# A change to a kernel

A Trainium2 kernel in Tile. Each change is traced through the code before it is run; then its result is given, and at the end why.

## The inputs

From the reference program:

~~~python
kernel_name = 'mk_recurrent_d1_jaxref_r4_6f8e87'
~~~

The reference program's inputs, by name, type and shape:

~~~text
L0_attn_x: float32 [4, 512, 512]
L0_attn_w_qkv: float32 [512, 1536]
L0_attn_w_out: float32 [512, 512]
L0_attn_q_gamma: float32 [32]
L0_attn_k_gamma: float32 [32]
L0_ffn_wq_gate: int32 [1408, 512]
L0_ffn_s_gate: float32 [1408]
L0_ffn_wq_up: int32 [1408, 512]
L0_ffn_s_up: float32 [1408]
L0_ffn_wq_down: int32 [512, 1408]
L0_ffn_s_down: float32 [512]
~~~

## The kernel

This version passes the check below. Parts that the changes do not touch are left out, as marked.

~~~python
from contextlib import ExitStack
import numpy as np
import concourse.bass as bass
import concourse.tile as tile
from concourse import mybir
from concourse.bass import ts
from concourse.masks import make_identity
from concourse._compat import with_exitstack
F32 = mybir.dt.float32
F32R = mybir.dt.float32r
U32 = mybir.dt.uint32
I32 = mybir.dt.int32
AF = mybir.ActivationFunctionType
ALU = mybir.AluOpType
AX = mybir.AxisListType
PSUM = bass.MemoryType.PSUM
P = 128
B, N, D = 4, 512, 512
NH, HD = 16, 32
HID = 1408
NT = N // P
NC = D // P
NF = HID // P
HPG = P // HD
LN_EPS = 1e-5
RMS_EPS = 1e-6
THETA = 10000.0
ZERO_POINT = 128.0
BIG = 1e30
EXACT_MAX = 4096.0
def rope_table():
    exponent = np.arange(0, HD, 2, dtype=np.float32) / np.float32(HD)
    inv_freq = np.float32(1.0) / np.float32(THETA) ** exponent
    freqs = np.arange(N, dtype=np.float32)[:, None] * inv_freq[None, :]
    emb = np.concatenate((freqs, freqs), axis=-1)
    sign = np.where(np.arange(HD) < HD // 2, -1.0, 1.0).astype(np.float32)
    k = np.stack((np.cos(emb), np.sin(emb) * sign), axis=1)
    q = k * np.float32(-1.0 / np.sqrt(HD))
    return np.ascontiguousarray(np.stack((q, k), axis=1).astype(np.float32))
@with_exitstack
def interleaved(
    ctx: ExitStack,
    tc: tile.TileContext,
    x: bass.AP,
    w_qkv: bass.AP,
    w_out: bass.AP,
    q_gamma: bass.AP,
    k_gamma: bass.AP,
    wq_gate: bass.AP,
    s_gate: bass.AP,
    wq_up: bass.AP,
    s_up: bass.AP,
    wq_down: bass.AP,
    s_down: bass.AP,
    rope: bass.AP,
    out: bass.AP,
    wide: bass.AP,
):
    nc = tc.nc
    xf = x.rearrange("b t d -> (b t) d")
# ... lines 61 to 70 stand in the diff
    ps_v = ctx.enter_context(tc.tile_pool(name="ps_v", bufs=1, space=PSUM))
    ps_d = ctx.enter_context(tc.tile_pool(name="ps_d", bufs=1, space=PSUM))
    ctx.enter_context(tc.manual_schedule())
    def work(name):
        return wk.tile([P, N], F32, tag="wk", name=name)
    def bank_a(name):
        return ps_a.tile([P, 512], F32, tag="a", name=name)
    def bank_t(name):
# ... lines 79 to 84 stand in the diff
            xt = xp.tile([P, D], F32, tag="x", name=f"x_{b}_{t}")
            nc.sync.dma_start(xt, xf[ts(b * NT + t, P), :])
# ... lines 87 to 98 stand in the diff
        nc.scalar.dma_start(gam[:, i, 1, half:HD], g[0:half].partition_broadcast(P))
    tab = const.tile([P, NT, 2, 2, HD], F32, name="tab")
    nc.scalar.dma_start(tab, rope.rearrange("(t p) a c d -> p t a c d", p=P))
    srow = work("srow")
    at = 0
    for s in (s_gate, s_up):
        n = s.shape[0] // P
        nc.scalar.dma_start(srow[at : at + n, 0:P], s.rearrange("(c p) -> c p", p=P))
# ... lines 107 to 116 stand in the diff
        out=mask,
        in_=mask,
        compare_op=ALU.is_ge,
        fill=BIG,
        base=N - P,
        pattern=[[-1, N]],
        channel_multiplier=1,
    )
    wout = const.tile([P, NC, D], F32, name="wout")
    wgT = const.tile([P, NC, HID], F32R, name="wgT")
    wuT = const.tile([P, NC, HID], F32R, name="wuT")
    wdT = const.tile([P, NF, D], F32R, name="wdT")
    scales = const.tile([P, 2 * NF], F32, name="scales")
    def prepare_scales():
        tp = bank_t("sps")
        nc.tensor.transpose(tp[:, 0:at], srow[0:at, 0:P], ident[0:at, 0:at])
        nc.vector.tensor_copy(scales, tp[:, 0:at])
    def prepare_table():
        tab_f = tab.rearrange("p t a c d -> p t (a c d)")
        gam_f = gam.rearrange("p a c d -> p (a c d)")
        nc.vector.tensor_tensor(
# ... lines 138 to 193 stand in the diff
        nc.vector.tensor_reduce(row, largest, AX.X, ALU.max)
        tp = bank_t("largest_t")
# ... lines 196 to 208 stand in the diff
            st = small.tile([P, nc.vector.BN_STATS_DIM], F32, tag="st", name=f"st_{b}_{t}")
# ... lines 210 to 225 stand in the diff
        tp3 = tp.rearrange("p (c r) -> p c r", r=P)
# ... lines 227 to 299 stand in the diff
                bank = bank_a(f"sc_{self.id}_{j}")
# ... lines 301 to 308 stand in the diff
                self.banks.append(bank)
# ... lines 310 to 317 stand in the diff
                    in0=self.banks[j][:, : self.keys],
                    in1=mask[:, N - self.keys :],
                    scale=1.0,
                    scalar=3.0e38,
                    op0=ALU.add,
                    op1=ALU.min,
                    accum_out=least,
                )
                nc.scalar.activation(
                    pr,
                    pr,
                    AF.Exp,
                    bias=least,
                    scale=-1.0,
                    accum_out=self.sums[:, self.t, j : j + 1],
                )
                self.probs.append(pr)
        def turn(self, n, scalar):
            tp = bank_t(f"pt_{self.id}_{n}")
            pT = ptp.tile([P, N], F32, tag="pT", name=f"pT_{self.id}_{n}")
            for i in range(self.per):
                for k in range(self.t + 1):
                    nc.tensor.transpose(
                        tp[:, ts(i * (self.t + 1) + k, P)],
                        self.probs[n * self.per + i][:, ts(k, P)],
# ... lines 343 to 365 stand in the diff
                    )
        def spread_sums(self):
            nc.vector.reciprocal(self.sums, self.sums)
            self.spread = work(f"spread_{self.id}")
            nc.gpsimd.tensor_copy(
                heads(self.spread),
                self.sums.rearrange("p t j -> p (t j)")
                .unsqueeze(2)
                .to_broadcast([P, NT * HPG, HD]),
            )
        def divide(self):
            tp = bank_t(f"rt_{self.id}")
            for t in range(NT):
# ... lines 379 to 389 stand in the diff
            bank = bank_a(f"h{i}_{b}_{f}")
            for c in range(NC):
                for a in (xh, xl):
                    nc.tensor.matmul(
                        bank,
                        lhsT=w[:, c, ts(f, P)],
                        rhs=a[:, c, :],
                        start=(c == 0 and a is xh),
                        stop=(c == NC - 1 and a is xl),
# ... lines 399 to 412 stand in the diff
            for a in range(2):
                nc.tensor.matmul(
                    bank,
                    lhsT=h[:, i, a, ts(t, P)],
                    rhs=wdT[:, f, :],
                    start=(i == 0 and a == 0),
                    stop=(f == fs[-1] and a == 1),
                )
        def add():
            at = acc[:, t, :]
            if g == 0:
                nc.vector.tensor_copy(at, bank)
            else:
                nc.vector.tensor_tensor(at, bank, at, ALU.add)
            if g == NC - 1:
                nc.gpsimd.tensor_tensor(at, at, sdown, ALU.mult)
        return add
    def gate_all(b):
        for t in range(NT):
            nc.scalar.activation(acc[:, t, :], acc[:, t, :], AF.Silu)
    def project_out(b, t):
        xr = xp.tile([P, D], F32, tag="x", name=f"xr_{b}_{t}")
        nc.sync.dma_start(xr, xf[ts(b * NT + t, P), :])
        bank = bank_a(f"so_{b}_{t}")
# ... lines 437 to 443 stand in the diff
            )
        o = work(f"o_{b}_{t}")
# ... lines 446 to 575 stand in the diff
    last.divide()
    for t in range(NT):
        project_out(B - 1, t)
@with_exitstack
def in_float32(
    ctx: ExitStack,
    tc: tile.TileContext,
    x: bass.AP,
    w_qkv: bass.AP,
    w_out: bass.AP,
    q_gamma: bass.AP,
    k_gamma: bass.AP,
    wq_gate: bass.AP,
    s_gate: bass.AP,
    wq_up: bass.AP,
    s_up: bass.AP,
    wq_down: bass.AP,
    s_down: bass.AP,
    rope: bass.AP,
    out: bass.AP,
):
    nc = tc.nc
    xf = x.rearrange("b t d -> (b t) d")
    of = out.rearrange("b t d -> (b t) d")
    const = ctx.enter_context(tc.tile_pool(name="const", bufs=1))
    xp = ctx.enter_context(tc.tile_pool(name="xp", bufs=2 * NT))
    xtp = ctx.enter_context(tc.tile_pool(name="xtp", bufs=1))
    seq = ctx.enter_context(tc.tile_pool(name="seq", bufs=4))
    pp = ctx.enter_context(tc.tile_pool(name="pp", bufs=6))
    ptp = ctx.enter_context(tc.tile_pool(name="ptp", bufs=6))
    wk = ctx.enter_context(tc.tile_pool(name="wk", bufs=8))
    small = ctx.enter_context(tc.tile_pool(name="small", bufs=4))
    ps_acc = ctx.enter_context(tc.tile_pool(name="ps_acc", bufs=4, space=PSUM))
    ps_mm = ctx.enter_context(tc.tile_pool(name="ps_mm", bufs=3, space=PSUM))
    ps_pv = ctx.enter_context(tc.tile_pool(name="ps_pv", bufs=1, space=PSUM))
    def work(name, dtype=F32):
        return wk.tile([P, N], dtype, tag="wk", name=name)
# ... lines 613 to 617 left out
    def evacuate(dst, src):
        copies[0] += 1
        if copies[0] % 2:
            nc.vector.tensor_copy(dst, src)
        else:
            nc.scalar.copy(dst, src)
    def load_x(b):
        tiles = []
        for t in range(NT):
            xt = xp.tile([P, D], F32, tag="x", name=f"x_{b}_{t}")
            nc.sync.dma_start(xt, xf[ts(b * NT + t, P), :])
            tiles.append(xt)
        return tiles
    ident = const.tile([P, P], F32, name="ident")
    make_identity(nc, ident)
    x_next = load_x(0)
    wqkv = const.tile([P, NC, 3 * D], F32, name="wqkv")
    for c in range(NC):
        nc.sync.dma_start(wqkv[:, c, :], w_qkv[ts(c, P), :])
    mask = const.tile([P, N], F32, name="mask")
    nc.gpsimd.memset(mask, 0.0)
    nc.gpsimd.affine_select(
# ... lines 640 to 643 left out
        base=N - P,
        pattern=[[-1, N]],
        channel_multiplier=1,
    )
    gam = const.tile([P, 2, 2, HD], F32, name="gam")
    half = HD // 2
    for i, g in enumerate((q_gamma, k_gamma)):
        nc.sync.dma_start(gam[:, i, 0, :], g.partition_broadcast(P))
        nc.sync.dma_start(gam[:, i, 1, 0:half], g[half:HD].partition_broadcast(P))
        nc.sync.dma_start(gam[:, i, 1, half:HD], g[0:half].partition_broadcast(P))
    tab = const.tile([P, NT, 2, 2, HD], F32, name="tab")
    nc.sync.dma_start(tab, rope.rearrange("(t p) a c d -> p t a c d", p=P))
    tab_f = tab.rearrange("p t a c d -> p t (a c d)")
    gam_f = gam.rearrange("p a c d -> p (a c d)")
    nc.vector.tensor_tensor(
        tab_f, tab_f, gam_f.unsqueeze(1).to_broadcast([P, NT, 4 * HD]), ALU.mult
    )
    wout = const.tile([P, NC, D], F32, name="wout")
    nc.sync.dma_start(wout, w_out.rearrange("(c p) m -> p c m", p=P))
    scales = const.tile([P, 2 * NF + NC], F32, name="scales")
    srow = work("srow")
    at = 0
    for s in (s_gate, s_up, s_down):
        n = s.shape[0] // P
# ... lines 668 to 670 left out
    nc.tensor.transpose(sps[:, 0:at], srow[0:at, 0:P], ident[0:at, 0:at])
    nc.vector.tensor_copy(scales, sps[:, 0:at])
    wgT = const.tile([P, NC, HID], F32, name="wgT")
    wuT = const.tile([P, NC, HID], F32, name="wuT")
    wdT = const.tile([P, NF, D], F32, name="wdT")
    def prepare(src, scale, n, dst, name):
        raw = work(f"raw_{name}", I32)
        nc.sync.dma_start(raw[:, : n * P], src)
        wf = work(f"wf_{name}")
        nc.vector.tensor_scalar(
            wf[:, : n * P], raw[:, : n * P], -ZERO_POINT, scale, ALU.add, ALU.mult
        )
        tp = mm_bank(f"wt_{name}")
        for c in range(n):
            nc.tensor.transpose(tp[:, ts(c, P)], wf[:, ts(c, P)], ident)
        tp3 = tp[:, : n * P].rearrange("p (c r) -> p c r", r=P)
        evacuate(dst, tp3)
    def preparations():
        for i, (src, dst) in enumerate(((wq_gate, wgT), (wq_up, wuT))):
            for f in range(NF):
                col = i * NF + f
                yield (src[ts(f, P), :], scales[:, col : col + 1], NC, dst[:, :, ts(f, P)], f"{i}_{f}")
        for m in range(NC):
            for f in range(0, NF, 4):
                n = min(4, NF - f)
                col = 2 * NF + m
                yield (
                    wq_down[ts(m, P), f * P : (f + n) * P],
                    scales[:, col : col + 1],
                    n,
                    wdT[:, f : f + n, ts(m, P)],
                    f"2_{m}_{f}",
                )
    todo = list(preparations())
    def normalise(b, x_tiles):
        xnT = xtp.tile([P, NC, N], F32, tag="xnT", name=f"xnT_{b}")
        mv = small.tile([P, NT, 2], F32, tag="mv", name=f"mv_{b}")
        for t in range(NT):
            st = small.tile([P, nc.vector.BN_STATS_DIM], F32, tag="st", name=f"st_{b}_{t}")
            nc.vector.bn_stats(st, x_tiles[t])
            nc.vector.bn_aggr(mv[:, t, :], st)
        rstd = small.tile([P, NT], F32, tag="ln_rstd", name=f"ln_rstd_{b}")
        nc.vector.tensor_scalar_add(rstd, mv[:, :, 1], LN_EPS)
        nc.scalar.sqrt(rstd, rstd)
        nc.vector.reciprocal(rstd, rstd)
        for t in range(NT):
            xn = work(f"xn_{b}_{t}")
            nc.vector.tensor_scalar(
                xn, x_tiles[t], mv[:, t, 0:1], rstd[:, t : t + 1], ALU.subtract, ALU.mult
            )
            tp = mm_bank(f"xnt_{b}_{t}")
            for c in range(NC):
                nc.tensor.transpose(tp[:, ts(c, P)], xn[:, ts(c, P)], ident)
            tp3 = tp.rearrange("p (c r) -> p c r", r=P)
            evacuate(xnT[:, :, ts(t, P)], tp3)
        return xnT
    def project_qkv(b, xnT):
        qT = seq.tile([P, NC, N], F32, tag="seq", name=f"qT_{b}")
        kT = seq.tile([P, NC, N], F32, tag="seq", name=f"kT_{b}")
        v = seq.tile([P, NT, D], F32, tag="seq", name=f"v_{b}")
        def rotated(t):
            banks = []
            for i in range(3):
                bank = acc_bank(f"qk_{b}_{t}_{i}") if i < 2 else mm_bank(f"v_{b}_{t}")
                for c in range(NC):
                    nc.tensor.matmul(
                        bank,
# ... lines 738 to 744 left out
            ss = small.tile([P, 2, NH], F32, tag="ss", name=f"ss_{b}_{t}")
            for i in range(2):
                sq = work(f"sq_{b}_{t}_{i}")
# ... lines 748 to 754 left out
            res = []
            for i in range(2):
# ... lines 757 to 764 left out
                qc = work(f"qc_{b}_{t}_{i}")
                qc3 = qc.rearrange("p (h d) -> p h d", d=HD)
                cos = tab[:, t, i, 0, :].unsqueeze(1).to_broadcast([P, NH, HD])
                nc.gpsimd.tensor_tensor(qc3, qn3, cos, ALU.mult)
                qs = work(f"qs_{b}_{t}_{i}")
                qs3 = qs.rearrange("p (h d) -> p h d", d=HD)
                for lo, hi in ((0, half), (half, 0)):
                    sin = tab[:, t, i, 1, lo : lo + half].unsqueeze(1)
# ... lines 773 to 781 left out
        def turn(t, pair):
            for i, dst in enumerate((qT, kT)):
                tp = mm_bank(f"qkt_{b}_{t}_{i}")
                for g in range(NC):
                    nc.tensor.transpose(tp[:, ts(g, P)], pair[i][:, ts(g, P)], ident)
                evacuate(dst[:, :, ts(t, P)], tp.rearrange("p (g r) -> p g r", r=P))
        before = None
        for t in range(NT):
            pair = rotated(t)
            if before is not None:
                turn(*before)
            before = (t, pair)
        turn(*before)
        return qT, kT, v
    def attention(b, qT, kT, v, between):
        oT = seq.tile([P, NC, N], F32, tag="seq", name=f"oT_{b}")
        sums, pvs = {}, {}
        def scores(g, t):
            if t == 0:
                sums[g] = small.tile([P, NT, HPG], F32, tag="sums", name=f"sums_{b}_{g}")
            keys = (t + 1) * P
            banks = []
            for j in range(HPG):
                bank = acc_bank(f"sc_{b}_{g}_{t}_{j}")
                rows = slice(j * HD, (j + 1) * HD)
                nc.tensor.matmul(
                    bank[:, :keys],
                    lhsT=qT[rows, g, ts(t, P)],
                    rhs=kT[rows, g, :keys],
                    start=True,
                    stop=True,
                )
                banks.append(bank)
            least = small.tile([P, HPG], F32, tag="least", name=f"least_{b}_{g}_{t}")
            probs = []
            for j in range(HPG):
                pr = pp.tile([P, N], F32, tag="pr", name=f"pr_{b}_{g}_{t}_{j}")
                nc.vector.tensor_tensor_reduce(
                    out=pr[:, :keys],
                    in0=banks[j][:, :keys],
                    in1=mask[:, N - keys :],
                    scale=1.0,
                    scalar=3.0e38,
                    op0=ALU.add,
                    op1=ALU.min,
                    accum_out=least[:, j : j + 1],
                )
                nc.scalar.activation(
                    pr[:, :keys],
                    pr[:, :keys],
                    AF.Exp,
                    bias=least[:, j : j + 1],
                    scale=-1.0,
                    accum_out=sums[g][:, t, j : j + 1],
                )
                probs.append(pr)
            return probs
        def values(g, t, probs):
            if t == 0:
                pvs[g] = ps_pv.tile([P, N], F32, tag="pv", name=f"pv_{b}_{g}")
            keys = (t + 1) * P
            turned = []
            for j in range(HPG):
                tp = mm_bank(f"pt_{b}_{g}_{t}_{j}")
                for k in range(t + 1):
                    nc.tensor.transpose(tp[:, ts(k, P)], probs[j][:, ts(k, P)], ident)
                pT = ptp.tile([P, N], F32, tag="pT", name=f"pT_{b}_{g}_{t}_{j}")
                evacuate(pT[:, :keys], tp[:, :keys])
                turned.append(pT)
            for k in range(t + 1):
                for j in range(HPG):
                    head = g * HPG + j
                    nc.tensor.matmul(
                        pvs[g][j * HD : (j + 1) * HD, ts(t, P)],
                        lhsT=v[:, k, ts(head, HD)],
                        rhs=turned[j][:, ts(k, P)],
                        start=(k == 0),
                        stop=(k == t),
                    )
            if t == NT - 1:
                finish(g)
# ... lines 863 to 875 left out
        before = None
# ... lines 877 to 885 left out
    def project_out(b, oT):
        s = seq.tile([P, NT, D], F32, tag="seq", name=f"s_{b}")
        for t in range(NT):
            bank = mm_bank(f"so_{b}_{t}")
            for g in range(NC):
                nc.tensor.matmul(
                    bank,
                    lhsT=oT[:, g, ts(t, P)],
                    rhs=wout[:, g, :],
                    start=(g == 0),
                    stop=(g == NC - 1),
                )
            evacuate(s[:, t, :], bank)
        return s
    def ffn(b, xnT, s, x_tiles):
        down = [acc_bank(f"dn_{b}_{t}") for t in range(NT)]
# ... lines 902 to 918 left out
        def contract(f, h):
            for t in range(NT):
                nc.tensor.matmul(
                    down[t],
                    lhsT=h[:, ts(t, P)],
                    rhs=wdT[:, f, :],
                    start=(f == 0),
                    stop=(f == NF - 1),
                )
        before = None
# ... lines 929 to 941 left out
        x_tiles = x_next
        xnT = normalise(b, x_tiles)
        qT, kT, v = project_qkv(b, xnT)
# ... lines 945 to 950 left out
        oT = attention(b, qT, kT, v, between)
        s = project_out(b, oT)
        ffn(b, xnT, s, x_tiles)
def attn_times_ffn(tc: tile.TileContext, *args: bass.AP):
    nc = tc.nc
    with tc.tile_pool(name="flag", bufs=1) as flag:
# ... lines 957 to 974 left out
def kernel(**inputs):
# ... lines 976 to 981 left out
    for name, a in given.items():
        arrays[f"in_{name}"] = a
        args.append(
            nc.dram_tensor(f"in_{name}", a.shape, mybir.dt.from_np(a.dtype), kind="ExternalInput").ap()
        )
    args.append(nc.dram_tensor("out_0", (B, N, D), F32, kind="ExternalOutput").ap())
# ... lines 988 to 991 left out
~~~

## The check

Each version is built for the chip and then run in the instruction-level simulator with its race detector on. The run must end, and the outputs must be finite and agree with the reference within bounds. A version can fail by a data race, a semaphore race, a deadlock, NaN or inf, wrong values, a read of memory that it has not written, or a refusal by the build. The simulator fills memory that was never written with NaN and refuses most reads of bytes that still belong to an earlier tile. Tile gives a tile its slot at its first write; tiles of one tag take their slots in the order in which the code first writes them, while other ready work may be reordered; a deadlock over slots is found when the kernel is built.

## Change 1, to the kernel above

~~~diff
--- before.py
+++ after.py
@@ -61,10 +61,13 @@
     of = out.rearrange("b t d -> (b t) d")
     const = ctx.enter_context(tc.tile_pool(name="const", bufs=1))
     seq = ctx.enter_context(tc.tile_pool(name="seq", bufs=1))
-    xp = ctx.enter_context(tc.tile_pool(name="xp", bufs=NT + 1))
+    two = ctx.enter_context(tc.tile_pool(name="two", bufs=2))
+    xp = ctx.enter_context(tc.tile_pool(name="xp", bufs=NT))
     pp = ctx.enter_context(tc.tile_pool(name="pp", bufs=6))
     ptp = ctx.enter_context(tc.tile_pool(name="ptp", bufs=4))
-    wk = ctx.enter_context(tc.tile_pool(name="wk", bufs=5))
+    qp = ctx.enter_context(tc.tile_pool(name="qp", bufs=NT))
+    tp_ = ctx.enter_context(tc.tile_pool(name="tmp", bufs=3))
+    wk = ctx.enter_context(tc.tile_pool(name="wk", bufs=3))
     small = ctx.enter_context(tc.tile_pool(name="small", bufs=4))
     ps_a = ctx.enter_context(tc.tile_pool(name="ps_a", bufs=4, space=PSUM))
     ps_t = ctx.enter_context(tc.tile_pool(name="ps_t", bufs=2, space=PSUM))
@@ -79,6 +82,11 @@
         return ps_t.tile([P, 512], F32, tag="t", name=name)
     def heads(a):
         return a.rearrange("p (h d) -> p h d", d=HD)
+    def copy(scalar, dst, src):
+        if scalar:
+            nc.scalar.copy(dst, src)
+        else:
+            nc.vector.tensor_copy(dst, src)
     def load_x(b):
         tiles = []
         for t in range(NT):
@@ -87,12 +95,13 @@
             tiles.append(xt)
         return tiles
     half = HD // 2
-    chunks = [list(range(3 * g, min(3 * g + 3, NF))) for g in range(NC)]
-    FC = len(chunks[0])
+    first = NF - 3 * (NC - 1)
+    chunks = [list(range(first))] + [list(range(first + 3 * g, first + 3 * g + 3)) for g in range(NC - 1)]
+    FC = 3
     ident = const.tile([P, P], F32, name="ident")
     make_identity(nc, ident)
     x_tiles = [load_x(0)] + [None] * (B - 1)
-    gam = const.tile([P, 2, 2, HD], F32, name="gam")
+    gam = work("gam")[:, 0 : 4 * HD].rearrange("p (a c d) -> p a c d", a=2, c=2)
     for i, g in enumerate((q_gamma, k_gamma)):
         nc.scalar.dma_start(gam[:, i, 0, :], g.partition_broadcast(P))
         nc.scalar.dma_start(gam[:, i, 1, 0:half], g[half:HD].partition_broadcast(P))
@@ -107,10 +116,14 @@
         at += n
     sdown = const.tile([P, D], F32, name="sdown")
     nc.scalar.dma_start(sdown, s_down.partition_broadcast(P))
-    wqkv = const.tile([P, NC, 3 * D], F32, name="wqkv")
-    for i in range(3):
+    wqkv = const.tile([P, NC, 3, NC, P], F32, name="wqkv")
+    def load_wqkv(groups):
         for c in range(NC):
-            nc.sync.dma_start(wqkv[:, c, ts(i, D)], w_qkv[ts(c, P), ts(i, D)])
+            nc.sync.dma_start(
+                wqkv[:, c, :, groups, :],
+                w_qkv[ts(c, P), :].rearrange("p (i g d) -> p i g d", i=3, g=NC)[:, :, groups, :],
+            )
+    load_wqkv(slice(0, 1))
     mask = const.tile([P, N], F32, name="mask")
     nc.gpsimd.memset(mask, 0.0)
     nc.gpsimd.affine_select(
@@ -138,56 +151,60 @@
             tab_f, tab_f, gam_f.unsqueeze(1).to_broadcast([P, NT, 4 * HD]), ALU.mult
         )
     def preparations():
-        for f in range(NF):
-            for name, src, dst in (("g", wq_gate, wgT), ("u", wq_up, wuT)):
-                yield src[ts(f, P), :], NC, dst[:, :, ts(f, P)], f"{name}_{f}"
-        for f in range(0, NF, 4):
-            n = min(4, NF - f)
-            for m in range(NC):
-                yield (
-                    wq_down[ts(m, P), f * P : (f + n) * P],
-                    n,
-                    wdT[:, f : f + n, ts(m, P)],
-                    f"d_{m}_{f}",
-                )
+        down = 0
+        for fs in chunks:
+            for f in fs:
+                for name, src, dst in (("g", wq_gate, wgT), ("u", wq_up, wuT)):
+                    yield src[ts(f, P), :], NC, dst[:, :, ts(f, P)], f"{name}_{f}"
+            while down <= fs[-1]:
+                n = min(4, NF - down)
+                for m in range(NC):
+                    yield (
+                        wq_down[ts(m, P), down * P : (down + n) * P],
+                        n,
+                        wdT[:, down : down + n, ts(m, P)],
+                        f"d_{m}_{down}",
+                    )
+                down += n
     todo = list(preparations())
     n_prep = len(todo)
-    n_down = n_prep - 2 * NF
     largest = const.tile([P, n_prep], F32, name="largest")
     loaded, ready = [], []
-    def load_weights(n, pool, tag):
-        for _ in range(n):
-            if todo:
-                src, k, dst, name = todo.pop(0)
-                raw = pool.tile([P, N], F32, tag=tag, name=f"w_{name}")
-                nc.sync.dma_start(raw[:, : k * P].bitcast(U32), src.bitcast(U32))
-                loaded.append((raw, k, dst, name))
-    def centre_weights(n):
-        for _ in range(n):
-            if loaded:
-                raw, k, dst, name = loaded.pop(0)
-                wf = raw[:, : k * P]
-                nc.gpsimd.tensor_scalar_add(wf, wf.bitcast(U32), -ZERO_POINT)
-                ready.append((wf, k, dst, name))
+    def load_weights():
+        if todo:
+            src, k, dst, name = todo.pop(0)
+            raw = xp.tile([P, N], F32, tag="x", name=f"w_{name}")[:, : k * P]
+            nc.sync.dma_start(raw.bitcast(U32), src.bitcast(U32))
+            loaded.append((raw, k, dst, name))
+    def convert_weights():
+        raw, k, dst, name = loaded.pop(0)
+        nc.scalar.copy(raw, raw.bitcast(U32))
+        ready.append((raw, k, dst, name))
     prepared = [0]
-    def turn_weights(n):
+    def turn_weights():
+        raw, k, dst, name = ready.pop(0)
+        tp = bank_t(f"wt_{name}")
+        for c in range(k):
+            nc.tensor.transpose(tp[:, ts(c, P)], raw[:, ts(c, P)], ident)
+        i = prepared[0]
+        prepared[0] += 1
+        nc.vector.tensor_scalar(
+            dst,
+            tp[:, : k * P].rearrange("p (c r) -> p c r", r=P),
+            -ZERO_POINT,
+            None,
+            ALU.add,
+            ALU.max,
+            accum_out=largest[:, i : i + 1],
+        )
+    def weights(n):
         for _ in range(n):
             if ready:
-                wf, k, dst, name = ready.pop(0)
-                tp = bank_t(f"wt_{name}")
-                for c in range(k):
-                    nc.tensor.transpose(tp[:, ts(c, P)], wf[:, ts(c, P)], ident)
-                i = prepared[0]
-                prepared[0] += 1
-                nc.vector.tensor_scalar(
-                    dst,
-                    tp[:, : k * P].rearrange("p (c r) -> p c r", r=P),
-                    0.0,
-                    None,
-                    ALU.add,
-                    ALU.max,
-                    accum_out=largest[:, i : i + 1],
-                )
+                turn_weights()
+        while loaded and len(ready) < 2:
+            convert_weights()
+        while todo and len(ready) + len(loaded) < NT:
+            load_weights()
     def find_wide():
         assert prepared[0] == n_prep
         row = small.tile([P, 1], F32, tag="row", name="largest_row")
@@ -196,13 +213,14 @@
         nc.tensor.transpose(tp[0:1, 0:P], row, ident)
         nc.vector.tensor_reduce(row[0:1, :], tp[0:1, 0:P], AX.X, ALU.max)
         nc.vector.tensor_single_scalar(wide, row[0:1, :], EXACT_MAX, ALU.is_gt)
-    qT = seq.tile([P, NC, N], F32, name="qT")
-    kT = seq.tile([P, NC, N], F32, name="kT")
-    v = seq.tile([P, NT, D], F32, name="v")
+    qT = seq.tile([P, N], F32, name="qT")
+    kT = seq.tile([P, N], F32, name="kT")
+    oT = seq.tile([P, NC, N], F32, name="oT")
+    xnT = seq.tile([P, NC, N], F32, name="xnT")
     xh = seq.tile([P, NC, N], F32R, name="xh")
     xl = seq.tile([P, NC, N], F32R, name="xl")
     acc = seq.tile([P, NT, D], F32, name="acc")
-    room = ctx.enter_context(tc.tile_pool(name="room", bufs=1))
+    h = seq.tile([P, FC, 2, N], F32R, name="h")
     def ln_stats(b):
         mv = small.tile([P, NT, 2], F32, tag="mv", name=f"mv_{b}")
         for t in range(NT):
@@ -210,16 +228,14 @@
             nc.vector.bn_stats(st, x_tiles[b][t])
             nc.vector.bn_aggr(mv[:, t, :], st)
         rstd = small.tile([P, NT], F32, tag="ln_rstd", name=f"ln_rstd_{b}")
-        nc.vector.tensor_scalar_add(rstd, mv[:, :, 1], LN_EPS)
-        nc.scalar.sqrt(rstd, rstd)
-        nc.vector.reciprocal(rstd, rstd)
+        nc.vector.tensor_scalar(rstd, mv[:, :, 1], LN_EPS, -0.5, ALU.add, ALU.pow)
         return mv, rstd
-    def ln_apply(b, t, mv, rstd):
+    def ln_apply(b, t, mv, rstd, engine):
         xt = x_tiles[b][t]
-        nc.vector.tensor_scalar(
+        engine.tensor_scalar(
             xt, xt, mv[:, t, 0:1], rstd[:, t : t + 1], ALU.subtract, ALU.mult
         )
-    def ln_turn(b, t, xnT):
+    def ln_turn(b, t):
         tp = bank_t(f"xnt_{b}_{t}")
         for c in range(NC):
             nc.tensor.transpose(tp[:, ts(c, P)], x_tiles[b][t][:, ts(c, P)], ident)
@@ -227,73 +243,67 @@
         cols = ts(t, P)
         nc.scalar.copy(xnT[:, :, cols], tp3)
         nc.scalar.copy(xh[:, :, cols], tp3)
-        nc.vector.tensor_tensor(xl[:, :, cols], tp3, xh[:, :, cols].bitcast(F32), ALU.subtract)
-    def project(b, t, xnT, extras):
-        banks = []
-        for i in range(3):
-            bank = bank_a(f"qkv{i}_{b}_{t}")
+        nc.gpsimd.tensor_tensor(
+            xl[:, :, cols], xnT[:, :, cols], xh[:, :, cols].bitcast(F32), ALU.subtract
+        )
+    class Projection:
+        def __init__(self, b, g):
+            self.b, self.g = b, g
+            self.v = two.tile([P, NT, P], F32, tag="v", name=f"v_{b}_{g}")
+            self.banks, self.qk = {}, {}
+        def product(self, t):
+            bank = bank_a(f"qkv_{self.b}_{self.g}_{t}")[:, : 3 * P]
             for c in range(NC):
                 nc.tensor.matmul(
-                    bank,
+                    bank.rearrange("p (i d) -> p i d", i=3),
                     lhsT=xnT[:, c, ts(t, P)],
-                    rhs=wqkv[:, c, ts(i, D)],
+                    rhs=wqkv[:, c, :, self.g, :],
                     start=(c == 0),
                     stop=(c == NC - 1),
                 )
-            banks.append(bank)
-            for e in extras[i]:
-                e()
-        ss = small.tile([P, 2, NH], F32, tag="ss", name=f"ss_{b}_{t}")
-        res = []
-        for i in range(2):
-            sq = work(f"sq_{b}_{t}_{i}")
-            nc.scalar.activation(sq, banks[i], AF.Square)
-            bank3 = heads(banks[i])
-            qc, qs = (
-                pp.tile([P, N], F32, tag="pr", name=f"q{c}_{b}_{t}_{i}") for c in "cs"
+            self.banks[t] = bank
+        def rotate(self, t):
+            bank = self.banks[t]
+            name = f"{self.b}_{self.g}_{t}"
+            sq = tp_.tile([P, 2 * P], F32, tag="tmp", name=f"sq_{name}")
+            nc.scalar.activation(sq, bank[:, : 2 * P], AF.Square)
+            nc.scalar.copy(self.v[:, t, :], bank[:, 2 * P :])
+            qk = qp.tile([P, 2 * P], F32, tag="qk", name=f"qk_{name}")
+            qs = tp_.tile([P, 2 * P], F32, tag="tmp", name=f"qs_{name}")
+            def four(a):
+                return a.rearrange("p (i h d) -> p i h d", i=2, d=HD)
+            def table(k, cols):
+                a = tab[:, t, :, k, cols]
+                return a.unsqueeze(2).to_broadcast([P, 2, HPG, a.shape[-1]])
+            bank4 = four(bank[:, : 2 * P])
+            nc.vector.tensor_tensor(four(qk), bank4, table(0, slice(0, HD)), ALU.mult)
+            for lo, hi in ((0, half), (half, 0)):
+                lo, hi = slice(lo, lo + half), slice(hi, hi + half)
+                nc.vector.tensor_tensor(
+                    four(qs)[:, :, :, lo], bank4[:, :, :, hi], table(1, lo), ALU.mult
+                )
+            ss = small.tile([P, 2 * HPG], F32, tag="ss", name=f"ss_{name}")
+            nc.vector.tensor_reduce(ss, heads(sq), AX.X, ALU.add)
+            nc.vector.tensor_scalar(ss, ss, 1.0 / HD, RMS_EPS, ALU.mult, ALU.add)
+            nc.vector.tensor_single_scalar(ss, ss, -0.5, ALU.pow)
+            nc.gpsimd.tensor_tensor(qk, qk, qs, ALU.add)
+            nc.gpsimd.tensor_tensor(
+                heads(qk), heads(qk), ss.unsqueeze(2).to_broadcast([P, 2 * HPG, HD]), ALU.mult
             )
-            cos = tab[:, t, i, 0, :].unsqueeze(1).to_broadcast([P, NH, HD])
-            nc.vector.tensor_tensor(heads(qc), bank3, cos, ALU.mult)
-            for lo, hi in ((0, half), (half, 0)):
-                sin = tab[:, t, i, 1, lo : lo + half].unsqueeze(1)
-                nc.vector.tensor_tensor(
-                    heads(qs)[:, :, lo : lo + half],
-                    bank3[:, :, hi : hi + half],
-                    sin.to_broadcast([P, NH, half]),
-                    ALU.mult,
-                )
-            nc.vector.tensor_reduce(ss[:, i, :], heads(sq), AX.X, ALU.add)
-            nc.gpsimd.tensor_tensor(qc, qc, qs, ALU.add)
-            res.append(qc)
-        nc.scalar.copy(v[:, t, :], banks[2])
-        nc.vector.tensor_scalar(ss, ss, 1.0 / HD, RMS_EPS, ALU.mult, ALU.add)
-        nc.scalar.sqrt(ss, ss)
-        nc.vector.reciprocal(ss, ss)
-        for i in range(2):
-            nc.gpsimd.tensor_tensor(
-                heads(res[i]),
-                heads(res[i]),
-                ss[:, i, :].unsqueeze(2).to_broadcast([P, NH, HD]),
-                ALU.mult,
-            )
-        return res
-    def turn(b, t, pair):
-        for i, dst in enumerate((qT, kT)):
-            tp = bank_t(f"qkt_{b}_{t}_{i}")
-            for g in range(NC):
-                nc.tensor.transpose(tp[:, ts(g, P)], pair[i][:, ts(g, P)], ident)
-            tp3 = tp.rearrange("p (g r) -> p g r", r=P)
-            if i == 0:
-                nc.scalar.copy(dst[:, :, ts(t, P)], tp3)
-            else:
-                nc.vector.tensor_copy(dst[:, :, ts(t, P)], tp3)
+            self.qk[t] = qk
+        def turn(self):
+            for i, dst in enumerate((qT, kT)):
+                tp = bank_t(f"qkt{i}_{self.b}_{self.g}")
+                for t in range(NT):
+                    nc.tensor.transpose(tp[:, ts(t, P)], self.qk[t][:, ts(i, P)], ident)
+                copy(i == 0, dst, tp)
     class Step:
-        def __init__(self, b, g, t, sums, pv):
-            self.b, self.g, self.t, self.sums, self.pv = b, g, t, sums, pv
+        def __init__(self, b, g, t, v, sums, pv):
+            self.b, self.g, self.t, self.v, self.sums, self.pv = b, g, t, v, sums, pv
             self.keys = (t + 1) * P
             self.id = f"{b}_{g}_{t}"
             self.per = min(HPG, N // self.keys)
-            self.probs, self.turned = [], []
+            self.rooms, self.probs, self.turned = [], [], []
         def scores(self):
             self.banks = []
             for j in range(HPG):
@@ -301,8 +311,8 @@
                 rows = slice(j * HD, (j + 1) * HD)
                 nc.tensor.matmul(
                     bank[:, : self.keys],
-                    lhsT=qT[rows, self.g, ts(self.t, P)],
-                    rhs=kT[rows, self.g, : self.keys],
+                    lhsT=qT[rows, ts(self.t, P)],
+                    rhs=kT[rows, : self.keys],
                     start=True,
                     stop=True,
                 )
@@ -310,8 +320,10 @@
             self.least = small.tile([P, HPG], F32, tag="least", name=f"least_{self.id}")
         def probabilities(self, *js):
             for j in js:
-                pr = pp.tile([P, N], F32, tag="pr", name=f"pr_{self.id}_{j}")
-                pr = pr[:, : self.keys]
+                i = j % self.per
+                if i == 0:
+                    self.rooms.append(pp.tile([P, N], F32, tag="pr", name=f"pr_{self.id}_{j}"))
+                pr = self.rooms[-1][:, i * self.keys : (i + 1) * self.keys]
                 least = self.least[:, j : j + 1]
                 nc.vector.tensor_tensor_reduce(
                     out=pr,
@@ -343,23 +355,14 @@
                         ident,
                     )
             used = self.per * self.keys
-            if scalar:
-                nc.scalar.copy(pT[:, :used], tp[:, :used])
-            else:
-                nc.vector.tensor_copy(pT[:, :used], tp[:, :used])
+            copy(scalar, pT[:, :used], tp[:, :used])
             self.turned += [pT[:, i * self.keys : (i + 1) * self.keys] for i in range(self.per)]
-        def turn_01(self):
-            self.turn(0, scalar=False)
-            self.turn(1, scalar=False)
-        def turn_23(self):
-            self.turn(2, scalar=True)
-            self.turn(3, scalar=False)
         def values(self):
             for k in range(self.t + 1):
                 for j in range(HPG):
                     nc.tensor.matmul(
                         self.pv[j * HD : (j + 1) * HD, ts(self.t, P)],
-                        lhsT=v[:, k, ts(self.g * HPG + j, HD)],
+                        lhsT=self.v[:, k, ts(j, HD)],
                         rhs=self.turned[j][:, ts(k, P)],
                         start=(k == 0),
                         stop=(k == self.t),
@@ -379,11 +382,11 @@
                 nc.tensor.transpose(tp[:, ts(t, P)], self.spread[:, ts(t, P)], ident)
             rT = work(f"rT_{self.id}")
             nc.scalar.copy(rT, tp)
-            nc.vector.tensor_tensor(qT[:, self.g, :], self.pv, rT, ALU.mult)
-    def steps(b, g):
+            nc.vector.tensor_tensor(oT[:, self.g, :], self.pv, rT, ALU.mult)
+    def steps(b, g, v):
         sums = small.tile([P, NT, HPG], F32, tag="sums", name=f"sums_{b}_{g}")
         pv = ps_v.tile([P, N], F32, tag="pv", name=f"pv_{b}_{g}")
-        return [Step(b, g, t, sums, pv) for t in range(NT)]
+        return [Step(b, g, t, v, sums, pv) for t in range(NT)]
     def hidden(b, f):
         banks = []
         for i, w in enumerate((wgT, wuT)):
@@ -399,14 +402,14 @@
                     )
             banks.append(bank)
         return banks
-    def gated(b, f, banks, h):
+    def gated(b, f, banks, to):
         sil = work(f"sil_{b}_{f}")
         gate, up = (scales[:, i * NF + f : i * NF + f + 1] for i in range(2))
         nc.scalar.activation(sil, banks[0], AF.Silu, scale=gate)
         nc.vector.scalar_tensor_tensor(sil, banks[1], up, sil, ALU.mult, ALU.mult)
-        nc.scalar.copy(h[:, 0, :], sil)
-        nc.gpsimd.tensor_tensor(h[:, 1, :], sil, h[:, 0, :].bitcast(F32), ALU.subtract)
-    def contract(b, g, t, h):
+        nc.scalar.copy(to[:, 0, :], sil)
+        nc.gpsimd.tensor_tensor(to[:, 1, :], sil, to[:, 0, :].bitcast(F32), ALU.subtract)
+    def contract(b, g, t):
         bank = ps_d.tile([P, D], F32, tag="dn", name=f"dn_{b}_{g}_{t}")
         fs = chunks[g]
         for i, f in enumerate(fs):
@@ -437,7 +440,7 @@
         for g in range(NC):
             nc.tensor.matmul(
                 bank,
-                lhsT=qT[:, g, ts(t, P)],
+                lhsT=oT[:, g, ts(t, P)],
                 rhs=wout[:, g, :],
                 start=(g == 0),
                 stop=(g == NC - 1),
@@ -446,130 +449,114 @@
         nc.vector.tensor_tensor(o, bank, acc[:, t, :], ALU.mult)
         nc.gpsimd.tensor_tensor(o, o, xr, ALU.add)
         nc.sync.dma_start(of[ts(b * NT + t, P), :], o)
-    def first_projection():
-        xnT = room.tile([P, NC, N], F32, tag="room", name="xnT_0")
-        mv, rstd = ln_stats(0)
-        for t in range(NT):
-            ln_apply(0, t, mv, rstd)
-        ln_turn(0, 0, xnT)
-        prepare_table()
-        load_weights(4, ptp, "pT")
-        def weights():
-            turn_weights(2)
-            centre_weights(2)
-            if len(todo) > n_down:
-                load_weights(2, ptp, "pT")
-        before = None
-        for t in range(NT):
-            extras = [[weights] for _ in range(3)]
-            if t + 1 < NT:
-                extras[0].append(lambda t=t: ln_turn(0, t + 1, xnT))
-            if before is not None:
-                extras[1].append(lambda before=before: turn(0, *before))
-            before = (t, project(0, t, xnT, extras))
-            if t == 0:
-                nc.sync.dma_start(wout, w_out.rearrange("(c p) m -> p c m", p=P))
-        weights()
-        prepare_scales()
-        assert len(todo) == n_down and not ready and not loaded
-        return lambda: turn(0, *before)
-    def later_projection(b, last):
-        xnT = room.tile([P, NC, N], F32, tag="room", name=f"xnT_{b}")
-        ln_turn(b, 0, xnT)
-        pairs = {}
-        def normal(t):
-            return lambda: ln_turn(b, t, xnT)
-        def result(t):
-            return lambda: project_out(b - 1, t)
-        def turned(t):
-            return lambda: turn(b, t, pairs[t])
-        plan = [
-            [[last.turn_01], [last.turn_23], [last.values, last.spread_sums, normal(1)]],
-            [[last.divide, normal(2)], [lambda: gate_all(b - 1), result(0)], [turned(0), result(1)]],
-            [[result(2), normal(3)], [turned(1)], [result(3)]],
-            [[], [turned(2)], []],
-        ]
-        for t in range(NT):
-            pairs[t] = project(b, t, xnT, plan[t])
-        return turned(3)
-    def hidden_window(b, g, fills):
-        h = room.tile([P, FC, 2, N], F32R, tag="room", name=f"hc_{b}_{g}")
-        for i, f in enumerate(chunks[g]):
+    def hidden_window(b, g, last, fresh):
+        fs = chunks[g]
+        for i, f in enumerate(fs):
             banks = hidden(b, f)
-            for e in fills[i]:
-                e()
+            if b == 0:
+                weights(2)
+            if i == 0:
+                if last is not None:
+                    last.turn(0, scalar=False)
+                    last.turn(1, scalar=False)
+                fresh.turn()
+            if i == 1 and last is not None:
+                last.turn(2, scalar=True)
+                last.turn(3, scalar=False)
             gated(b, f, banks, h[:, i])
-        for e in sum(fills[len(chunks[g]) :], []):
-            e()
-        return h
-    def attention_window(b, g, h):
-        s = steps(b, g)
+        if last is not None:
+            last.values()
+            last.spread_sums()
+    def attention_window(b, g, s, fresh, late):
+        def project(t):
+            if fresh is not None:
+                if fresh.b != b:
+                    ln_turn(fresh.b, t)
+                fresh.product(t)
+            if b == 0:
+                weights(1)
+        def rotate(t):
+            if fresh is not None:
+                fresh.rotate(t)
         s[0].scores()
         s[0].probabilities(0, 1, 2, 3)
-        add = contract(b, g, 0, h)
+        for e in late:
+            e()
+        add = contract(b, g, 0)
+        s[1].scores()
+        project(0)
         add()
-        s[1].scores()
-        s[1].probabilities(0, 1, 2)
-        add = contract(b, g, 1, h)
+        s[1].probabilities(0, 1, 2, 3)
         s[0].turn(0, scalar=False)
-        s[1].probabilities(3)
+        rotate(0)
+        add = contract(b, g, 1)
+        s[0].values()
         add()
-        s[0].values()
         s[2].scores()
-        s[2].probabilities(0)
-        s[1].turn(0, scalar=False)
-        s[2].probabilities(1)
-        s[1].turn(1, scalar=True)
-        add = contract(b, g, 2, h)
+        project(1)
+        s[2].probabilities(0, 1, 2, 3)
+        s[1].turn(0, scalar=True)
+        s[1].turn(1, scalar=False)
+        rotate(1)
+        add = contract(b, g, 2)
         s[1].values()
-        s[2].probabilities(2, 3)
         add()
         s[3].scores()
+        project(2)
+        s[3].probabilities(0, 1)
         s[2].turn(0, scalar=True)
-        s[3].probabilities(0)
+        s[3].probabilities(2)
         s[2].turn(1, scalar=False)
-        s[3].probabilities(1)
+        s[3].probabilities(3)
+        add = contract(b, g, 3)
         s[2].turn(2, scalar=True)
-        add = contract(b, g, 3, h)
-        s[3].probabilities(2)
         s[2].turn(3, scalar=False)
+        add()
+        rotate(2)
+        project(3)
         s[2].values()
-        add()
-        s[3].probabilities(3)
-        return s[3]
-    last = None
-    for b in range(B):
-        tail = later_projection(b, last) if b else first_projection()
-        for g in range(NC):
-            if g == 0:
-                fills = [[tail], [], [], []]
-            else:
-                fills = [
-                    [last.turn_01],
-                    [last.turn_23],
-                    [last.values, last.spread_sums],
-                    [last.divide],
-                ]
-            if b == 0 and g < 3:
-                load_weights(4, wk, "wk")
-                def weights():
-                    centre_weights(2)
-                    turn_weights(2)
-                fills[1].append(weights)
-                fills[2].append(weights)
-            h = hidden_window(b, g, fills)
-            if b == 0 and g == 3:
-                find_wide()
-            if g == 1 and b + 1 < B:
-                x_tiles[b + 1] = load_x(b + 1)
-            if g == NC - 1 and b + 1 < B:
-                mv, rstd = ln_stats(b + 1)
-            last = attention_window(b, g, h)
-            if g == NC - 1 and b + 1 < B:
-                for t in range(NT):
-                    ln_apply(b + 1, t, mv, rstd)
-    last.turn_01()
-    last.turn_23()
+        rotate(3)
+    units = [(b, g) for b in range(B) for g in range(NC)]
+    def prologue():
+        mv, rstd = ln_stats(0)
+        for t in range(NT):
+            ln_apply(0, t, mv, rstd, nc.vector)
+        prepare_table()
+        fresh = Projection(0, 0)
+        for t in range(NT):
+            ln_turn(0, t)
+        load_wqkv(slice(1, NC))
+        for t in range(NT):
+            weights(2)
+            fresh.product(t)
+            fresh.rotate(t)
+        prepare_scales()
+        return fresh
+    fresh, last, norm = prologue(), None, None
+    for u, (b, g) in enumerate(units):
+        hidden_window(b, g, last, fresh)
+        if (b, g) == (0, 1):
+            nc.sync.dma_start(wout, w_out.rearrange("(c p) m -> p c m", p=P))
+        if g == NC - 1 and b + 1 < B:
+            x_tiles[b + 1] = load_x(b + 1)
+            mv, rstd = ln_stats(b + 1)
+            for t in range(NT):
+                ln_apply(b + 1, t, mv, rstd, nc.gpsimd)
+        if (b, g) == (0, NC - 1):
+            find_wide()
+        late = []
+        if last is not None:
+            late.append(last.divide)
+        if g == 0 and b:
+            gate_all(b - 1)
+            for t in range(NT):
+                late.append(lambda t=t: project_out(b - 1, t))
+        s = steps(b, g, fresh.v)
+        fresh = Projection(*units[u + 1]) if u + 1 < len(units) else None
+        attention_window(b, g, s, fresh, late)
+        last = s[3]
+    for n in range(HPG):
+        last.turn(n, scalar=n % 2)
     gate_all(B - 1)
     last.values()
     last.spread_sums()
~~~

### Trace

**Step 1. The diff, hunk by hunk.**
- Pools: `xp` 5→4, new `two` (2), `qp` (4), `tmp` (3), `wk` 5→3. PSUM pools keep `ps_a` 4, `ps_t` 2, `ps_v` 1, `ps_d` 1.
- `copy` helper; chunks become [0,1], [2,3,4], [5,6,7], [8,9,10]; `gam` moves to a `wk` slot.
- `wqkv` becomes [P, NC, 3, NC, P], loaded by head group.
- Weight pipeline: tag "x" only, ACT converts, DVE centres while evacuating.
- `qT`, `kT` shrink to one group; `oT`, `xnT`, `h` are fixed tiles; `room` goes.
- LN: `pow`, an engine argument, and the `xl` subtraction on GpSimd.
- `Projection` replaces `project` and `turn`: one "a" bank per t.
- `Step`: own `v`, shared probability rooms, `oT` as result.
- Windows and driver: projection of unit u+1 inside the attention window of unit u.

**Step 2. Space.** Const bytes: ident 512, tab 2048, sdown 2048, wqkv 24576, mask 2048, wout 8192, three FFN weights 67584, scales 96, largest 160; sum 107264. Seq: 2048+2048+5·8192+12288 = 57344. Rotating: two 4096, xp 8192, pp 12288, ptp 8192, qp 4096, tmp 3072, wk 6144; sum 46080. Small: seven tags, 256 B padded, times 4 = 1024. Total 211712. The Trainium skill gives about 208 KiB usable. The remaining bytes, about 1,200, leave room for a small flag tile. PSUM is 4+2+1+1 = 8 banks.

**Step 3. Are weights ready before use?** Items: chunk 0 has 4 gate/up and 4 down (f 0..3); chunk 1 has 6 and 4 (f 4..7); chunk 2 has 6; chunk 3 has 6 and 4; total 34. Prologue calls of `weights(2)` turn 0, 0, 2, 2, giving 4: f=0,1 ready. Hidden (0,0) brings 8, covering down 0..3 before `contract`. Attention adds 4, giving 12. Hidden (0,1) reaches 18, including down 4..7; attention 22. Hidden (0,2) reaches 28; attention 32. Hidden (0,3) reads items 24..29 and reaches 34. `assert prepared[0] == n_prep` holds.

**Step 4. Tag "x".** Four x tiles have their last read in `ln_turn(0, t)`, before the first `weights(2)`. Ready plus loaded never exceeds 4. `load_x(1)` comes after item 34. `project_out` takes `xr` after all `ln_turn(1, t)`. Four slots suffice.

**Step 5. Other slots in SBUF.** `wk`: `gam` and `srow` are the only prologue tiles; later spread, rT and o are consumed in turn. `two`: v(u) is last read by `last.values()` in hidden u+1, before v(u+2) is written in attention u+1. `qp`: four qk tiles are read by `fresh.turn()` before the next four. `pp`: s[1] holds 2 rooms, s[2] adds 4, making 6; s[3] takes two with s[2]'s four, and each further one follows a `turn`. `ptp`: s[1].values precedes s[2]'s four. All of these fit in written order.

**Step 6. Persistent tiles.** `qT` is overwritten after all four scores of the previous unit. `xnT` for b+1 is written in attention (b,3), after product (b,3) ran in attention (b,2). `xh` and `xl` were last read by hidden (b,3). `project_out(b-1, t)` reads `acc` before the g=0 `add` rewrites it. `pv` is read by `divide` in `late`, before `s[0].values()`. Each write follows the old readers.

**Step 7. Operands.** GpSimd's `xl` subtraction reads `xnT` and `xh`, both SBUF; rotate's GpSimd operations read qk, qs and ss, also SBUF. DVE operations take one PSUM operand at most. Product output is 384 fp32, inside one bank. `gam` is written by ACT-queue DMAs before `prepare_table`. Centring after an fp32 transpose of integers up to 255 is exact. No illegal operand appears.

**Step 8. Tag "a", four banks.** The attention window reads:
`s[1].scores()` / `project(0)` / `add()` / `s[1].probabilities(0, 1, 2, 3)`.
s[0]'s banks have been read. `s[1].scores()` first-writes four banks. `project(0)` calls `fresh.product(0)`, whose `bank_a(f"qkv_...")` is a fifth. Can any earlier bank be free? The first reader of `sc_0_0_1_0` is the `tensor_tensor_reduce` in `probabilities`, which stands after `project(0)`. So the fifth bank's slot depends on later-written work. The old window put `probabilities` directly behind `scores`, and its projection held three banks plus one, never five.

**Step 9. Is that merely a cross-engine wait?** PE could pause at product(0) until DVE reads score bank 0; that alone need not close a cycle with per-engine order. The DVE work written before that read must be traced. At (0,0), `fresh` exists and `b == 0`, so `project(0)` next runs `weights(1)` with `ready` nonempty. `turn_weights` issues PE transposes into `wt_...`, behind product(0) on PE, then a DVE `tensor_scalar` that reads them. After it DVE has `add()`, then `probabilities`.

The chain is: product(0) waits for score bank 0's release; the release waits for DVE probabilities; these stand behind DVE's weight evacuation; that waits for PE transposes standing behind product(0). The cycle closes when PE and DVE keep written order. `ctx.enter_context(tc.manual_schedule())` points to written order. `ps_t` has two banks, but spare ones do not help, since the transposes are behind product(0) on PE.

**Step 10. Other trips.** `s[2].scores(); project(1)` repeats the pattern: rotate(0) has freed the projection bank, then 4+1 are needed again. `s[3].scores(); project(2)` does so too. `project(3)` comes after all of s[3]'s probabilities and rotate(2), so it fits. For b ≥ 1 the weight call vanishes and only the fifth-bank dependence remains. A scheduler free to lift `add` and the probabilities ahead of the weight evacuation could escape. The printed lines do not define `manual_schedule`.

**Step 11. Weighing.** Readiness of weights, SBUF slots, persistent reuse and operand rules close. The standing fault is the fifth "a" tile before any score reader, with a PE/DVE cycle at unit (0,0). It would be met when slots are assigned during the build, before any value exists. The forecast is a deadlock, with doubt only over how much reordering manual scheduling permits.

Verdict before the run: it deadlocks (chance of passing: 24 in 100).

### Result

The version deadlocked.

~~~text
DeadlockException: Deadlock detected!
Tile w_g_4_477 (needed by I-478, InstDMACopy from kernel.py::177) is waiting for a slot of tag 'x' of pool 'xp' (bufs=4); all of that tag's slots are held by w_g_2_368, w_g_3_421, w_u_2_370, w_u_3_423.
Tile qkv_0_1_0_465 (needed by I-466, InstMatmult from kernel.py::257) is waiting for a slot of tag 'a' of pool 'ps_a' (bufs=4); all of that tag's slots are held by sc_0_0_1_0_456, sc_0_0_1_1_458, sc_0_0_1_2_460, sc_0_0_1_3_462.
If the tiles on a line above must be live at the same time, raise bufs= for their tag or give some of them another tag.
  line 975, in kernel: with tile.TileContext(nc) as tc:
~~~

## Trying a fix

Steps 8 and 9 found it: `qkv_0_1_0` is the fifth tile of tag 'a', against four held by `sc_0_0_1_0` to `sc_0_0_1_3`. `w_g_4` in 'xp' waits because `weights(1)` stands behind that product. Step 10 names the twins, `project(1)` and `project(2)`.

~~~diff
--- before.py
+++ after.py
@@ -485,7 +485,7 @@
         add = contract(b, g, 0)
         s[1].scores()
-        project(0)
         add()
         s[1].probabilities(0, 1, 2, 3)
+        project(0)
         s[0].turn(0, scalar=False)
         rotate(0)
@@ -494,6 +494,6 @@
         add()
         s[2].scores()
+        s[2].probabilities(0, 1, 2, 3)
         project(1)
-        s[2].probabilities(0, 1, 2, 3)
         s[1].turn(0, scalar=True)
         s[1].turn(1, scalar=False)
@@ -503,6 +503,6 @@
         add()
         s[3].scores()
+        s[3].probabilities(0, 1)
         project(2)
-        s[3].probabilities(0, 1)
         s[2].turn(0, scalar=True)
         s[3].probabilities(2)
~~~

Each product now follows the reads that free at least one score bank, and `rotate(0)` and `rotate(1)` still precede the next four scores. `project(3)` and the hidden windows also find read banks. Counts for 'x', 'pr', 'pT', 'qk' and 'tmp' stay closed in written order, and no space is added. What remains is a fault that the deadlock hid, such as a refusal of a new access pattern or of `pow`, or wrong values. Chance of passing: 83 in 100.

The patched version was refused by the build.

~~~text
DOES NOT COMPILE: (TensorScalarPtr: I-168)Source Kernel "kernel:"File "kernel.py",line 231 [INTERNAL_ERROR] [NCC_IXCG864] ISA check failed
 6# 0x00005630752BA59B in bin/walrus_driver
[cut]
~~~

### A second try, on top of the first

The run shows the first fault gone: slots were assigned, and a refusal that the deadlock hid now shows. The message names a TensorScalarPtr, I-168, at line 231, and is cut after the stack. The hunk that starts at new line 228 has `bn_stats` on 228, `bn_aggr` on 229, the `rstd` tile on 230 and, on 231, the `tensor_scalar` with `ALU.add, ALU.pow`. Its old form had the same input `mv[:, :, 1]` and addend and compiled, so the likely cause is `ALU.pow`, new in this change. The same operation stands in `rotate`, on `ss`. This repair supplies the inverse square root without it: add, ScalarE's `sqrt`, then VectorE's `reciprocal`, as both places had it before. Both are mended, since the message need not list a second refusal.

~~~diff
--- before.py
+++ after.py
@@ -229,5 +229,7 @@
             nc.vector.bn_aggr(mv[:, t, :], st)
         rstd = small.tile([P, NT], F32, tag="ln_rstd", name=f"ln_rstd_{b}")
-        nc.vector.tensor_scalar(rstd, mv[:, :, 1], LN_EPS, -0.5, ALU.add, ALU.pow)
+        nc.vector.tensor_scalar_add(rstd, mv[:, :, 1], LN_EPS)
+        nc.scalar.sqrt(rstd, rstd)
+        nc.vector.reciprocal(rstd, rstd)
         return mv, rstd
     def ln_apply(b, t, mv, rstd, engine):
@@ -286,5 +288,6 @@
             nc.vector.tensor_reduce(ss, heads(sq), AX.X, ALU.add)
             nc.vector.tensor_scalar(ss, ss, 1.0 / HD, RMS_EPS, ALU.mult, ALU.add)
-            nc.vector.tensor_single_scalar(ss, ss, -0.5, ALU.pow)
+            nc.scalar.sqrt(ss, ss)
+            nc.vector.reciprocal(ss, ss)
             nc.gpsimd.tensor_tensor(qk, qk, qs, ALU.add)
             nc.gpsimd.tensor_tensor(
~~~

The three replaced operations on `rstd` are those that the passing kernel compiled, and `ss` gets the same pair on a smaller tile. No tile, slot or byte is added, and the ScalarE steps wait only on work written earlier, so no cycle returns. The risk left is a second refusal behind this one, such as GpSimd's `tensor_scalar` with two pointer scalars or a reordered DMA pattern, or a value fault in the first complete run. Chance of passing: 81 in 100.

The patched version passed the check.

The run confirms both patches together; it was not on a chip. The patch cures both faults for the check. It gives up writing the first three products of a window ahead of the first reductions of the group just scored, and the change's `ALU.pow`, so ScalarE's `sqrt` stands between two VectorE steps again. No run tested `project(1)`, `project(2)` or the `ss` line alone, so that each needed mending is not proven, nor that `ALU.pow` was what line 231 was refused for.

## Why change 1 failed

Two rules decide the case. A tile takes its slot at its first write, and a slot returns only after its readers: this comes from the check's text and the first message. Before the change no projection stood in the attention window, so no fifth `a` tile came between a group's scores and its first reduction.

The second rule is the build's own test of each instruction, made after slots are assigned. Nothing is wrong with the slots or the order of the refused instruction. With `ALU.pow` as its second operation it was refused, and without it, in the sequence of add, `sqrt` and `reciprocal`, the kernel built. The `sqrt` and `reciprocal` stood in both places before the change; whether the build would also refuse the `pow` on `ss` was not run.

On a chip. The build stops while the instructions are being ordered, so no program exists and nothing reaches a chip.

On a chip. The build stops while the instructions are being ordered, so no program exists and nothing reaches a chip.

The trace in hindsight. Steps 8 and 9 decided the first fault, and the verdict was right. One remark in step 8 is false: the old window did not always put `probabilities` directly behind `scores`, since `s[2].turn(0, scalar=True)` stood between them for `s[3]`. That turn takes no `a` bank, so the forecast does not rest on the remark. The trace did not mention the wait on tag `x`, which is a consequence.

The trace missed the second fault. Step 1 lists `pow`, and step 7 weighs the operands and the memories they lie in, but not whether the build takes that operation. Had the slots closed, the version would still have failed.

The doubt about `manual_schedule` is settled in effect: no reordering let `probabilities` free a bank. That VectorE closes the loop stays likely, since the message names no instruction of it. The repeats that step 10 names at `project(1)` and `project(2)` are reordered in the patched version; whether they would block alone was not run.

To carry over. When a new PSUM tile is placed between the writes and the reads of a group that already fills its tag, count the live slots at its first write. Then check whether the group's readers stand, on their engine, behind work that needs instructions queued after the new tile's writer. Check separately each operation that the kernel did not use before: a deadlock ends the build before the instruction test can refuse it.
